# A change to a kernel

A Trainium2 kernel in raw Bass. Each change is traced through the code before it is run; then its result is given, and at the end why.

## The inputs

From the reference program:

~~~python
kernel_name = 'mk_recurrent_d2_jaxref_r8_d492d1'
~~~

The reference program's inputs, by name, type and shape:

~~~text
L0_attn_x: float32 [16, 256, 128]
L0_attn_A: float32 [64, 64]
L0_attn_Bw: float32 [64, 128]
L0_attn_Bb: float32 [64]
L0_attn_Cw: float32 [128, 64]
L0_attn_Cb: float32 [128]
L0_attn_Dw: float32 [128, 128]
L0_attn_Db: float32 [128]
L0_attn_W_ih: float32 [384, 128]
L0_attn_b_ih: float32 [384]
L0_attn_W_hh: float32 [384, 128]
L0_attn_b_hh: float32 [384]
L0_attn_proj_w: float32 [128, 128]
L0_attn_proj_b: float32 [128]
L0_attn_gate_w: float32 [2, 128]
L0_attn_gate_b: float32 [2]
L0_ffn_Wr: float32 [128, 8]
L0_ffn_W1: float32 [8, 128, 512]
L0_ffn_b1: float32 [8, 512]
L0_ffn_W2: float32 [8, 512, 128]
L0_ffn_b2: float32 [8, 128]
L1_attn_wq: float32 [1024, 128]
L1_attn_bq: float32 [1024]
L1_attn_wk: float32 [1024, 128]
L1_attn_bk: float32 [1024]
L1_attn_wv: float32 [1024, 128]
L1_attn_bv: float32 [1024]
L1_attn_wo: float32 [128, 1024]
L1_attn_bo: float32 [128]
L1_ffn_router_w: float32 [160, 128]
L1_ffn_expert_bias: float32 [160]
L1_ffn_w_gate: float32 [160, 64, 128]
L1_ffn_w_down: float32 [160, 128, 64]
L1_ffn_w_gate_shared: float32 [64, 128]
L1_ffn_w_down_shared: float32 [128, 64]
~~~

## The kernel

This version passes the check below. Parts that the changes do not touch are left out, as marked.

~~~python
from contextlib import ExitStack
import numpy as np
import concourse.bass as bass
from concourse import mybir
ALU = mybir.AluOpType
ACT = mybir.ActivationFunctionType
F32 = mybir.dt.float32
BF16 = mybir.dt.bfloat16
I32 = mybir.dt.int32
F32R = mybir.dt.float32r
U8 = mybir.dt.uint8
AX_X = mybir.AxisListType.X
P = 128
B, T = 16, 256
NTOK = B * T
NT = NTOK // P
NG = NTOK // 512
E0, F0 = 8, 512
FC = F0 // P
CAP0 = int(NTOK * 1.25 / E0)
# ... lines 21 to 28 left out
E1, TOPK1, F1 = 160, 8, 64
SLOT_TILES = -(-(NTOK * TOPK1 // P + E1 // 2) // 8) * 8
SLOTS = SLOT_TILES * P
NBODY = SLOT_TILES // 8
HB = B // 2
class Count:
    def __init__(self, sem):
        self.sem, self.n = sem, 0
# ... lines 37 to 40 left out
def build(nc, x, gin_w, half_w, misc_w, cols, rows, b2, w1, b1, w2,
          attn_w, attn_cols, attn_rows, router, router_row, w_gate, w_down, shared_gate, shared_down,
          jcols, sel_w, iotas, out):
    with ExitStack() as ctx:
        def sb(name, shape, dt=F32):
            return ctx.enter_context(nc.sbuf_tensor(name, shape, dt))
        def bank(name):
            return ctx.enter_context(nc.psum_tensor(name, [P, 512], F32))
        def sem(name):
            return ctx.enter_context(nc.semaphore(name))
        x_tok = sb("x_tok", [P, NT, P])
        xn_tok = sb("xn_tok", [P, NT, P])
        xnT = sb("xnT", [P, NTOK])
# ... lines 54 to 66 left out
        def sb(name, shape, dt=F32, stack=layer0):
            return stack.enter_context(nc.sbuf_tensor(name, shape, dt))
# ... lines 69 to 73 left out
        gin = sb("gin", [P, 4, B, T])
        hist_g = sb("hist_g", [P, B, T + 1])
        hist_s = sb("hist_s", [P, B, T + 1])
# ... lines 77 to 99 left out
        scr = hist_g[:, :, :].rearrange("p b t -> p (b t)")
        scr2 = hist_s[:, :, :].rearrange("p b t -> p (b t)")
        layer0.close()
        def sb(name, shape, dt=F32):
            return ctx.enter_context(nc.sbuf_tensor(name, shape, dt))
        def under(name, before, shape, dt):
            with ExitStack() as stack:
                if before:
                    stack.enter_context(nc.sbuf_tensor(name + "_before", [P, before], F32))
                return stack.enter_context(nc.sbuf_tensor(name, shape, dt))
        w_high1 = under("w_high1", NTOK, [P, 2 * HEADS * HD], F32R)
        gate1 = sb("gate1", [P, E1 * F1])
        down_stack = ExitStack()
        down1 = down_stack.enter_context(nc.sbuf_tensor("down1", [P, E1 // 2, P], F32))
        down_stack.close()
        comb = sb("comb", [P, NT, E1])
        place = sb("place", [P, NT, E1])
        w_high0 = under("w_high0", NTOK // 2, [P, 2 * HEADS * HD], F32R)
        att = sb("att", [P, NT, P])
        chosen = att[:, :, :].rearrange("p n d -> p (n d)")[:, 0:NT * E1 // 2].bitcast(BF16) \
            .rearrange("p (n e) -> p n e", e=E1)
# ... lines 121 to 126 stand in the diff
        arows = sb("arows", [P, HEADS * HD + P])
        sg_w = sb("sg_w", [P, F1])
        sd_w = sb("sd_w", [F1, P])
        place8 = sb("place8", [P, NT, TOPK1])
        slot = sb("slot", [P, NT, TOPK1], I32)
        w8 = sb("w8", [P, NT, TOPK1])
        top8 = sb("top8", [P, NT, TOPK1])
        pair_row = sb("pair_row", [1, 4 * P], U8)
        edge = sb("edge", [P, SLOT_TILES])
        iota = sb("iota", [P, P + E1 // 2])
        slot_iota, pair_iota = iota[:, 0:P], iota[:, P:P + E1 // 2]
        jcol = sb("jcol", [P, 4])
        tile_e = sb("tile_e", [P, 4])
        tile_edge = sb("tile_edge", [P, 4])
        tile_u8 = sb("tile_u8", [P, 4], U8)
        rows_g = sb("rows_g", [P, 16, P])
        small = rows_g[:, :, :].rearrange("p n d -> p (n d)")
        rT = small[:, 0:E1]
        cnt_f, cnt_inc, cnt_even, first_odd = (small[:, E1 + E1 // 2 * k:E1 + E1 // 2 * (k + 1)] for k in range(4))
        sel_f = small[:, E1:E1 + 63]
        cnt_i = small[:, 3 * E1:3 * E1 + E1 // 2].bitcast(I32)
# ... lines 148 to 154 left out
        def sb(name, shape, dt=F32, stack=attn_stack):
            return stack.enter_context(nc.sbuf_tensor(name, shape, dt))
# ... lines 157 to 169 left out
        def sb(name, shape, dt=F32):
            return ctx.enter_context(nc.sbuf_tensor(name, shape, dt))
# ... lines 172 to 179 left out
        ps_y = ctx.enter_context(nc.psum_tensor("ps_y", [P, 2, 512], F32))
        ps_t = [bank("ps_t0"), bank("ps_t1")]
        ps_r, ps_n, ps_zv, ps_rows = ps_rec[0], ps_rec[1], ps_t[0], ps_t[1]
        ps_qk, ps_v, ps_s, ps_ctx, ps_o = ps_rec[0], ps_rec[1], ps_up, ps_t[0], ps_t[1]
# ... lines 184 to 257 left out
        w_split = sem("w_split")
        xr_high = sem("xr_high")
        xr_ready = sem("xr_ready")
        qk_high = sem("qk_high")
        q_mm = sem("q_mm")
        qk_ready = sem("qk_ready")
        v_mm = sem("v_mm")
        v_ready = sem("v_ready")
        scores_done = sem("scores_done")
        max_ready = sem("max_ready")
        exp_done = sem("exp_done")
        tr_done = sem("tr_done")
        pt_copied = [sem("pt_copied0"), sem("pt_copied1")]
        pv_done = sem("pv_done")
        normed = sem("normed")
        ctxt_done = sem("ctxt_done")
        ctxT_ready = sem("ctxT_ready")
        out_done = sem("out_done")
        o_evicted = sem("o_evicted")
        weights_done = sem("weights_done")
        acc1_used = sem("acc1_used")
        own_ready = sem("own_ready")
# ... lines 280 to 286 stand in the diff
        x_in, x_turned, xT_ready, up1_done, silu1_done, h_turned, hT_ready, down1_done, y_out, y_stored = (
            [sem(f"{name}{h}") for h in range(2)] for name in
            ("x_in", "x_turned", "xT_ready", "up1_done", "silu1_done", "h_turned", "hT_ready",
             "down1_done", "y_out", "y_stored"))
        recip_done = sem("recip_done")
        xs_dram = nc.dram_tensor("xs_dram", (SLOTS, P), F32, kind="Internal").ap()
        ys_dram = nc.dram_tensor("ys_dram", (SLOTS, P), F32, kind="Internal").ap()
        xs0_dram = nc.dram_tensor("xs0_dram", (SLOTS0 + 2 * NTOK, P), F32, kind="Internal").ap()
        ys0_dram = nc.dram_tensor("ys0_dram", (SLOTS0 + P, P), F32, kind="Internal").ap()
        pair_dram = nc.dram_tensor("pair_dram", (4 * P,), U8, kind="Internal").ap()
        par_dram = nc.dram_tensor("par_dram", (4 * P,), F32, kind="Internal").ap()
        block = ctx.enter_context(nc.Block())
        @block.sync
        def _(sp):
            xd = x.rearrange("(n p) d -> p n d", p=P)
            for c in range(4):
                sp.dma_start(x_tok[:, 8 * c:8 * c + 8, :], xd[:, 8 * c:8 * c + 8, :]).then_inc(x_loaded[c], 16)
            sp.wait_ge(zeros_ready, 1)
            with sp.Fori(0, SLOTS0 // 1024) as i:
                sp.dma_start(xs0_dram[bass.ds(i * 1024, 1024), :].rearrange("(p r) d -> p (r d)", p=P), zeros[:, :]) \
                    .then_inc(zeroed0, 16)
            sp.dma_start(ys0_dram[SLOTS0:, :], zeros[:, 0:P]).then_inc(zeroed0, 16)
            with sp.Fori(0, SLOTS // 1024) as i:
                sp.dma_start(xs_dram[bass.ds(i * 1024, 1024), :].rearrange("(p r) d -> p (r d)", p=P), zeros[:, :]) \
                    .then_inc(zeroed, 16)
            def load_unit(g):
                sp.dma_start(slots0_x[:, :, :], xs0_dram[bass.ds(g * 256, 256), :].rearrange("(s p) d -> p s d", p=P)) \
# ... lines 314 to 317 left out
            sp.sem_inc(y0_stored, 16)
            with sp.Fori(0, UNITS0 * E0) as g:
# ... lines 320 to 322 left out
                sp.dma_start(ys0_dram[bass.ds(g * 256, 256), :].rearrange("(s p) d -> p s d", p=P),
                             slots0_y[:, :, :]).then_inc(y0_stored, 16)
            sp.wait_ge(x1_ready, NG)
            sp.wait_ge(x0_in, 16 * (UNITS0 * E0 + 1))
            for dst, src in ((rT, router), (rrow, router_row), (sg_w[:, :], shared_gate),
                             (sd_w[:, :], shared_down), (aw[:, :, :], attn_w.rearrange("p (k n) -> p k n", k=4)),
# ... lines 329 to 332 left out
            sp.dma_start(gate1[:, :], w_gate).then_inc(experts_loaded, 16)
# ... lines 334 to 339 left out
            sp.wait_ge(weights_done, 2 * 128)
            sp.dma_start(down1[:, :, :], w_down.rearrange("p (k n) -> p k n", n=P)).then_inc(experts_loaded, 16)
            def load_slots(it, h):
                sp.dma_start(slots_x[:, h, :].rearrange("p (s d) -> p s d", d=P),
                             xs_dram[bass.ds(it * 1024 + h * 512, 512), :].rearrange("(s p) d -> p s d", p=P)) \
                    .then_inc(x_in[h], 16)
            for k in range(2):
                sp.wait_ge(scattered[k], 16 * NT * TOPK1 // 2)
            sp.wait_ge(o_evicted, HB)
            for h in range(2):
                load_slots(0, h)
                sp.wait_ge(x_turned[h], 1)
                load_slots(1, h)
                sp.sem_inc(y_stored[h], 16)
            with sp.Fori(0, NBODY) as it:
                for h in range(2):
                    sp.wait_ge(x_turned[h], it + 2)
                    load_slots((it + 2) % NBODY, h)
                for h in range(2):
                    sp.wait_ge(y_out[h], it + 2)
                    sp.dma_start(ys_dram[bass.ds(it * 1024 + h * 512, 512), :].rearrange("(s p) d -> p s d", p=P),
# ... lines 361 to 367 stand in the diff
            for h in range(2):
                sp.wait_ge(x_in[h], 16 * (NBODY + 2))
                sp.wait_ge(y_stored[h], 16 * (NBODY + 1))
        @block.gpsimd
        def _(pool):
            nc.gpsimd.memset(zeros[:, :], 0.0).then_inc(zeros_ready, 1)
            def load_expert(e):
                pool.dma_start(w1_sb[:, e % 2, :], w1[e]).then_inc(w1_loaded[e % 2], 16)
                pool.dma_start(w2_sb[:, e % 2, :, :], w2[e].rearrange("(c p) d -> p c d", p=P)) \
                    .then_inc(w2_loaded[e % 2], 16)
            load_expert(0)
            load_expert(1)
            pool.wait_ge(slots0_ready, 1)
            pool.wait_ge(zeroed0, 16 * (SLOTS0 // 1024 + 1))
            pool.wait_ge(rnn_ready, STEPS_RESIDENT + 1)
            for n in range(NT):
                for k in range(2):
                    if n:
                        pool.wait_ge(scattered0[k], 16 * n)
                    nc.gpsimd.indirect_dma_start(xs0_dram, bass.IndirectOffsetOnAxis(ap=slot_to[:, n, k:k + 1], axis=0),
                                                 xn_tok[:, n, :], None).then_inc(scattered0[k], 16)
# ... lines 389 to 395 left out
            for n in range(NT):
                for k, dst in enumerate((xn_tok, second)):
                    if n:
                        pool.wait_ge(gathered0[k], 16 * n)
                    nc.gpsimd.indirect_dma_start(dst[:, n, :], None, ys0_dram,
                                                 bass.IndirectOffsetOnAxis(ap=slot_from[:, n, k:k + 1], axis=0)) \
# ... lines 402 to 404 left out
            for n in range(NT):
                for k in range(TOPK1):
                    if n or k >= 2:
                        pool.wait_ge(scattered[k % 2], 16 * (n * (TOPK1 // 2) + k // 2))
                    nc.gpsimd.indirect_dma_start(xs_dram, bass.IndirectOffsetOnAxis(ap=slot[:, n, k:k + 1], axis=0),
                                                 xn_tok[:, n, :], None).then_inc(scattered[k % 2], 16)
            for h in range(2):
                pool.wait_ge(y_stored[h], 16 * (NBODY + 1))
            for i in range(NT * TOPK1):
                if i >= 16:
                    pool.wait_ge(acc1_used, i - 15)
                if i >= 3:
                    pool.wait_ge(gathered[(i - 3) % 16], 16 * ((i - 3) // 16 + 1))
                nc.gpsimd.indirect_dma_start(rows_g[:, i % 16, :], None, ys_dram,
                                             bass.IndirectOffsetOnAxis(
# ... lines 420 to 422 left out
        def _(act):
# ... lines 424 to 430 left out
            def layer_norm(layer, scratch):
                for c in range(4):
                    act.wait_ge(centred, 4 * layer + c + 1)
                    nc.scalar.activation(scratch[:, 1024 * c:1024 * c + 1024],
                                         xn_tok[:, 8 * c:8 * c + 8, :].rearrange("p n d -> p (n d)"),
                                         ACT.Square).then_inc(squared, 1)
                act.wait_ge(var_ready, layer + 1)
                nc.scalar.activation(ln_std[:, :], ln_sq[:, :], ACT.Sqrt, bias=eps_col[:, :], scale=1.0 / P) \
                    .then_inc(std_ready, 1)
            layer_norm(0, scr2)
            for g in range(NG):
                act.wait_ge(turned, g + 1)
                nc.scalar.copy(xnT[:, 512 * g:512 * g + 512], ps_t[g % 2][:, :]).then_inc(xnT_ready, 1)
# ... lines 444 to 452 left out
            nc.scalar.activation(gate[:, :, :], gate[:, :, :], ACT.Tanh, scale=0.5).then_inc(exps_ready, 1)
            def step(t):
                act.wait_ge(r_done, t + 1)
                nc.scalar.activation(th_r[:, :], ps_r[:, 0:16], ACT.Tanh, scale=0.5).then_inc(thr_ready, 1)
                act.wait_ge(zv_done, t + 1)
                nc.scalar.activation(th_zv[:, :, :].rearrange("p k b -> p (k b)"), ps_zv[:, 0:32], ACT.Tanh,
                                     scale=0.5).then_inc(thzv_ready, 1)
                act.wait_ge(sumn_ready, t + 1)
                nc.scalar.activation(cand[:, :], sumn[:, :], ACT.Tanh, scale=0.5).then_inc(cand_ready, 1)
# ... lines 462 to 464 left out
            def unit(e, g):
                for j, chunks in enumerate(((0,), (1, 2), (3,), ())):
                    step(STEPS_BEFORE + g * 4 + j)
                    for c in chunks:
# ... lines 469 to 471 left out
                        nc.scalar.activation(h_sb[:, c % 2, :], ps_up[c % 2][:, 0:256], ACT.Gelu,
                                             bias=b1_sb[:, bass.ds(e * 4 + c, 1)]).then_inc(gelu_ready, 1)
# ... lines 474 to 490 left out
            for c in range(4):
                act.wait_ge(acc_final, c + 1)
                nc.scalar.activation(gin[:, 0, :, :].rearrange("p b t -> p (b t)")[:, 1024 * c:1024 * c + 1024],
                                     xn_tok[:, 8 * c:8 * c + 8, :].rearrange("p n d -> p (n d)"), ACT.Tanh, scale=0.5) \
                    .then_inc(silu_th, 1)
            layer_norm(1, att_flat)
            for g in range(NG):
                act.wait_ge(turned, NG + g + 1)
                nc.scalar.copy(xnT[:, 512 * g:512 * g + 512], ps_t[g % 2][:, :]).then_inc(xnT_ready, 1)
# ... lines 500 to 502 left out
            for n in range(NT):
                act.wait_ge(probs1_mm, n + 1)
                nc.scalar.activation(comb[:, n, :], ps_rec[n % 2][:, 0:E1], ACT.Sigmoid).then_inc(probs1_ready, 1)
            def copy_inputs(b, x):
                nc.scalar.activation(xb[:, :], xnT[:, bass.ds((b % B) * T, T)], ACT.Identity).then_inc(xb_ready, 1)
            def inputs_high(b, x):
                nc.scalar.activation(xr[:, 0, :], xnT[:, bass.ds((b % B) * T, T)], ACT.Identity).then_inc(xr_high, 1)
            def qk_out(p, j, x, waits):
                act.wait_ge(q_mm, p + 1 + x)
                if waits:
                    act.wait_ge(scores_done, p * 2 - 2)
                nc.scalar.activation(qT[:, j % 2, 0, :], ps_qk[:, 0:T], ACT.Identity, bias=acols[:, 0, j:j + 1])
                nc.scalar.activation(kT[:, j % 2, 0, :], ps_qk[:, T:2 * T], ACT.Identity, bias=acols[:, 1, j:j + 1]) \
                    .then_inc(qk_high, 1)
            def probs_out(h, waits):
                act.wait_ge(tr_done, h + 1)
                if waits:
                    act.wait_ge(pv_done, h - 1)
                nc.scalar.copy(probsT[:, 1, :, :].rearrange("p c t -> p (c t)"), ps_y[:, 1, :]) \
                    .then_inc(pt_copied[1], 1)
            def ctx_out(p, waits):
                act.wait_ge(ctxt_done, p + 1)
# ... lines 525 to 530 stand in the diff
                    for a in range(2):
                        h = p * 2 + a
                        act.wait_ge(max_ready, h + 1)
                        if not (first and j == 0):
                            act.wait_ge(tr_done, h - 1)
                        for i in range(2):
                            nc.scalar.activation(probs[:, a, i, :], ps_s[a][:, T * i:T * i + T], ACT.Exp,
                                                 bias=negmax[:, a, i:i + 1],
                                                 accum_out=sums[:, j % 4, i, a:a + 1]).then_inc(exp_done, 1)
                        if a == 0:
                            if not (first and j == 0):
                                probs_out(h - 1, not (first and j == 1))
                            if j == PAIRS - 1:
                                copy_inputs(b + 1, x)
                            if not (first and j < 2):
                                ctx_out(p - 2, not (first and j == 2))
# ... lines 547 to 552 stand in the diff
                        act.wait_ge(x_in[h], 16 * (NBODY + 2))
                        act.wait_ge(y_stored[h], 16 * (NBODY + 1))
                inputs_high(b0, x)
                if x:
                    act.wait_ge(q_mm, b0 * PAIRS + 1 + x)
                    nc.scalar.copy(xb[:, :], xnT[:, T * b0:T * b0 + T]).then_inc(xb_ready, 1)
                else:
                    copy_inputs(0, 0)
                qk_out(b0 * PAIRS, 0, x, False)
                attend(b0, x, True)
                with act.Fori(b0 + 1, b0 + HB) as b:
                    attend(b, x, False)
                probs_out((b0 + HB) * HEADS - 1, True)
                for p in (b0 * PAIRS + HB * PAIRS - 2, b0 * PAIRS + HB * PAIRS - 1):
                    ctx_out(p, True)
            attend_half(0, 0)
            for h in range(2):
                act.sem_inc(silu1_done[h], 1)
            act.sem_inc(y_out[0], 1)
            def xT_out(it, h):
                act.wait_ge(x_turned[h], it + 1)
                nc.scalar.copy(slots_xT[:, h, :], ps_rec[h][:, :]).then_inc(xT_ready[h], 1)
            def silu(it, h):
                act.wait_ge(up1_done[h], it + 1)
                act.wait_ge(h_turned[h], it + 1)
                nc.scalar.activation(hid[:, h, :], ps_up[h][:, :], ACT.Silu).then_inc(silu1_done[h], 1)
            for h in range(2):
                xT_out(0, h)
            nc.scalar.activation(ln_std[:, 0:1], ln_std[:, 0:1], ACT.Silu)
            with act.Fori(0, NBODY) as it:
                for h in range(2):
                    silu(it, h)
                for h in range(2):
                    xT_out(it + 1, h)
                act.wait_ge(down1_done[0], it + 1)
                act.wait_ge(y_stored[0], 16 * (it + 1))
                nc.scalar.copy(slots_y[:, 0, :], ps_t[0][:, :]).then_inc(y_out[0], 1)
            for g in range(NG):
                act.wait_ge(shared_mm, g + 1)
# ... lines 592 to 601 stand in the diff
            def turn(g, layer=0):
                pe.wait_ge(xn_ready, 4 * layer + g // 2 + 1)
                if g >= 2:
                    pe.wait_ge(xnT_ready, NG * layer + g - 1)
                for s in range(4):
                    last = nc.tensor.transpose(ps_t[g % 2][:, 128 * s:128 * s + 128], xn_tok[:, 4 * g + s, :], ident)
                last.then_inc(turned, 1)
            turn(0)
            for g in range(NG):
                if g + 1 < NG:
                    turn(g + 1)
                pe.wait_ge(xnT_ready, g + 1)
                for k, dst in enumerate((ps_up[0][:, :], ps_up[1][:, :], ps_y[:, 0, :], ps_y[:, 1, :])):
                    if g:
                        pe.wait_ge(gin_act if k < 2 else gin_dve, 2 * (g - 1) + k % 2 + 1)
                    nc.tensor.matmul(dst, ginw[:, 128 * k:128 * k + 128], xnT[:, 512 * g:512 * g + 512],
                                     start=True, stop=True).then_inc(gin_mm, 1)
                for s in range(4):
                    n = 4 * g + s
                    nc.tensor.matmul(ps_rec[0][:, 10 * n:10 * n + 10], xnT[:, 128 * n:128 * n + 128], rgT,
                                     start=True, stop=False)
# ... lines 623 to 629 left out
            def keep_warm(n):
                for _ in range(n):
                    nc.tensor.matmul(ps_y[:, 1, :], warm_b[:, 0:P], warm_b[:, 0:512], start=True, stop=True)
# ... lines 633 to 673 left out
            def down(g, ep, wbuf, j):
# ... lines 675 to 678 left out
                for s in range(2):
                    last = nc.tensor.matmul(ps_y[:, 0, P * s:P * s + P], h_sb[:, j % 2, P * s:P * s + P],
# ... lines 681 to 693 left out
            pe.wait_ge(gin_act, 2 * NG)
            pe.wait_ge(gin_dve, 2 * NG)
# ... lines 696 to 715 left out
            for n in range(NT):
# ... lines 717 to 723 left out
                nc.tensor.matmul(ps_t[n % 2][:, 0:128], hist_g[:, b, 1 + 128 * h:129 + 128 * h], projT,
                                 start=True, stop=False)
                nc.tensor.matmul(ps_t[n % 2][:, 0:128], ones[0:1, :], rows_sb[0:1, 256:384],
                                 start=False, stop=True).then_inc(y_ready, 1)
            for g in range(NG):
# ... lines 729 to 731 left out
            for n in range(NT):
                pe.wait_ge(xnT_ready, NG + n // 4 + 1)
# ... lines 734 to 761 left out
            def qk_mm(b, j, p, x):
# ... lines 763 to 766 left out
                for k in range(2):
                    cols_k = slice(HEADS * HD * k + P * j, HEADS * HD * k + P * j + P)
# ... lines 769 to 783 left out
            def both_scores(j):
                for i in range(2):
                    for k, (a_, b_) in enumerate(((0, 0), (0, 1), (1, 0))):
                        for a in range(2):
                            rows_a = slice(HD * a, HD * a + HD)
# ... lines 789 to 793 left out
            def turn_probs(h, p, a, waits):
# ... lines 795 to 797 left out
                for kc in range(2):
                    for i in range(2):
                        last = nc.tensor.transpose(ps_y[:, a, T * kc + P * i:T * kc + P * i + P],
# ... lines 801 to 820 left out
            def project(p, j, b_out):
                pe.wait_ge(ctxT_ready, p + 1)
                if j == 0 and b_out is not None:
                    pe.wait_ge(o_evicted, b_out)
# ... lines 825 to 829 left out
            def attend(b, x, first):
                for j in range(PAIRS):
                    p = b * PAIRS + j
                    early = first and j == 0
# ... lines 834 to 837 left out
                    for a in range(2):
                        h = p * 2 + a
                        if not (early and a == 0):
                            turn_probs(h - 1, p - 1 + a, 1 - a, not (first and 2 * j + a - 1 < 2))
                        if not early:
                            values(h - 2, p - 1, (j - 1) % PAIRS, a, x, not (first and j == 1))
                        if a == 0:
                            if not (first and j < 2):
                                turn_ctx(p - 2, p + 1 + x)
                            qk_mm(b + (j + 1) // PAIRS, (j + 1) % PAIRS, p + 1, x)
                        else:
                            v_mm_(b + (j + 1) // PAIRS, (j + 1) % PAIRS, p + 1, x, not (first and j < 2))
                            if not (first and j < 2):
                                jo = (j - 2) % PAIRS
                                project(p - 2, jo, None if first else b)
            def attend_half(b0, x):
# ... lines 854 to 857 left out
                with pe.Fori(b0 + 1, b0 + HB) as b:
                    attend(b, x, False)
                p = (b0 + HB) * PAIRS
# ... lines 861 to 869 left out
            pe.wait_ge(o_evicted, HB)
            pe.wait_ge(v_ready, HB * PAIRS + 1)
            pe.wait_ge(qk_ready, HB * PAIRS + 1)
            for h in range(2):
                pe.sem_inc(h_turned[h], 1)
# ... lines 875 to 882 left out
            def turn_hidden(it, h):
                pe.wait_ge(silu1_done[h], it + 2)
                for s in range(4):
                    last = nc.tensor.transpose(ps_y[:, h, P * s:P * s + P], hid[:, h, P * s:P * s + P], ident)
                last.then_inc(h_turned[h], 1)
            next_word = [pe.alloc_register(f"next_word{h}") for h in range(2)]
            def load_word(it, h):
                pe.reg_load(next_word[h], words[0:1, bass.ds(it * 2 + h, 1)])
# ... lines 891 to 894 left out
            with pe.Fori(0, NBODY) as it:
# ... lines 896 to 898 left out
                    pairs.append([nc.s_assert_within((word // 256 ** s) % 128, 0, E1 // 2 - 1,
                                                     skip_runtime_bounds_check_because="the table holds pairs")
                                  for s in range(4)])
                for h in range(2):
                    pe.wait_ge(xT_ready[h], it + 1)
                    pe.wait_ge(silu1_done[h], it + 1)
                    for s in range(4):
                        last = nc.tensor.matmul(ps_up[h][:, P * s:P * s + P], slots_xT[:, h, P * s:P * s + P],
                                                gate1[:, bass.ds(pairs[h][s] * P, P)], start=True, stop=True)
                    last.then_inc(up1_done[h], 1)
                turn_hidden(it, 0)
                load_word(it + 1, 0)
                turn_slots(it + 1, 0)
                turn_hidden(it, 1)
                load_word(it + 1, 1)
                turn_slots(it + 1, 1)
                for h in range(2):
                    pe.wait_ge(hT_ready[h], it + 1)
                    pe.wait_ge(y_out[h], it + 1)
                    for s in range(4):
                        last = nc.tensor.matmul(ps_t[h][:, P * s:P * s + P], hidT[:, h, P * s:P * s + P],
# ... lines 920 to 946 stand in the diff
            def chain(ins):
                dve.wait_ge(dve_done, steps.raised_by(ins))
            def across(col, shape):
                return col.unsqueeze(len(shape) - 1).to_broadcast(shape)
            V = nc.vector
            chain(V.memset(eps_col[:, :], EPS))
            def layer_norm(layer, scratch):
                for c in range(4):
                    s = slice(8 * c, 8 * c + 8)
                    if layer == 0:
                        dve.wait_ge(x_loaded[c], 16)
                    chain(V.tensor_reduce(ln_sum[:, s], x_tok[:, s, :], AX_X, ALU.add))
                    chain(V.tensor_scalar(ln_mean[:, s], ln_sum[:, s], 1.0 / P, None, ALU.mult))
                    V.tensor_tensor(xn_tok[:, s, :], x_tok[:, s, :], across(ln_mean[:, s], [P, 8, P]), ALU.subtract) \
                        .then_inc(centred, 1)
                for c in range(4):
                    s = slice(8 * c, 8 * c + 8)
                    dve.wait_ge(squared, 4 * layer + c + 1)
                    red = V.tensor_reduce(ln_sq[:, s],
                                          scratch[:, 1024 * c:1024 * c + 1024].rearrange("p (n d) -> p n d", d=P),
                                          AX_X, ALU.add)
# ... lines 968 to 970 left out
                for c in range(4):
                    s = slice(8 * c, 8 * c + 8)
                    V.tensor_tensor(xn_tok[:, s, :], xn_tok[:, s, :], across(ln_rstd[:, s], [P, 8, P]), ALU.mult) \
# ... lines 974 to 982 left out
            for g in range(NG):
                dve.wait_ge(gin_mm, 4 * g + 3)
                V.tensor_scalar(gin[:, 2, 2 * g:2 * g + 2, :], ps_y[:, 0, :].rearrange("p (b t) -> p b t", b=2),
                                gin_bias[:, 2:3], None, ALU.add).then_inc(gin_dve, 1)
                dve.wait_ge(gin_mm, 4 * g + 4)
                V.tensor_scalar(gin[:, 3, 2 * g:2 * g + 2, :], ps_y[:, 1, :].rearrange("p (b t) -> p b t", b=2),
# ... lines 989 to 1048 left out
            dve.sem_inc(y0_out, 1)
# ... lines 1050 to 1070 left out
            def unit(e, g):
# ... lines 1072 to 1075 left out
                V.tensor_tensor(slots0_y[:, :, :], ps_y[:, 0, 0:256].rearrange("p (s d) -> p s d", d=P),
                                b2_sb[:, bass.ds(e * P, P)].unsqueeze(1).to_broadcast([P, 2, P]), ALU.add) \
# ... lines 1078 to 1088 left out
            for n in range(NT):
                dve.wait_ge(y_scaled, n + 1)
                V.scalar_tensor_tensor(out=gin[:, 2, n // 2, 128 * (n % 2):128 * (n % 2) + 128],
                                       in0=ps_t[n % 2][:, 0:128], scalar=gate[:, n, 1:2],
                                       in1=gin[:, 1, n // 2, 128 * (n % 2):128 * (n % 2) + 128],
                                       op0=ALU.mult, op1=ALU.add).then_inc(y_used, 1)
                if n >= NT // 2:
# ... lines 1096 to 1098 left out
                    for m in (2 * n - NT, 2 * n - NT + 1):
                        V.tensor_scalar(xn_tok[:, m, :], xn_tok[:, m, :], w0[:, m, 0:1], None, ALU.mult) \
                            .then_inc(first_scaled, 1)
                    for m in (2 * n - NT, 2 * n - NT + 1):
                        dve.wait_ge(first_scaled, m + 1)
                        last = V.scalar_tensor_tensor(out=xn_tok[:, m, :], in0=second[:, m, :], scalar=w0[:, m, 1:2],
                                                      in1=xn_tok[:, m, :], op0=ALU.mult, op1=ALU.add)
# ... lines 1106 to 1108 left out
            moe = xn_tok[:, :, :].rearrange("p n d -> p (n d)")
            s_all = gin[:, 2, :, :].rearrange("p b t -> p (b t)")
            x_all = x_tok[:, :, :].rearrange("p n d -> p (n d)")
            quarters = [slice(1024 * c, 1024 * c + 1024) for c in range(4)]
# ... lines 1113 to 1119 left out
            dve.wait_ge(x1_ready, NG)
# ... lines 1121 to 1186 left out
                last = V.tensor_reduce(tile_e[:, c:c + 1], junk[:, c % 2, 0:E1 // 2], AX_X, ALU.add)
            chain(last)
            chain(V.tensor_scalar(tile_e[:, :], tile_e[:, :], float(E1 // 2 - 1), None, ALU.min))
            V.tensor_copy(tile_u8[:, :], tile_e[:, :]).then_inc(table_ready, 1)
            for c in range(4):
                last = V.scalar_tensor_tensor(out=junk[:, c % 2, 0:E1 // 2], in0=pair_iota, scalar=tile_e[:, c:c + 1],
                                              in1=first_odd, op0=ALU.is_equal, op1=ALU.mult,
                                              accum_out=tile_edge[:, c:c + 1])
                chain(last)
            V.scalar_tensor_tensor(out=tile_edge[:, :], in0=jcol[:, :], scalar=-float(P), in1=tile_edge[:, :],
                                   op0=ALU.mult, op1=ALU.add).then_inc(table_ready, 1)
            chain(V.tensor_reduce(ln_sum[:, :], top8[:, :, :], AX_X, ALU.add))
            chain(V.tensor_scalar(ln_sum[:, :], ln_sum[:, :], 1e-9, None, ALU.add))
            chain(V.reciprocal(ln_mean[:, :], ln_sum[:, :]))
            def weights_of(n, k):
                if not (isinstance(n, int) and n == 0 and k < 2):
                    dve.wait_ge(weights_done, n * TOPK1 + k - 1)
                V.scalar_tensor_tensor(out=junk[:, k % 2, :], in0=place[:, n, :], scalar=place8[:, n, k:k + 1],
                                       in1=comb[:, n, :], op0=ALU.is_equal, op1=ALU.mult,
                                       accum_out=w8[:, n, k:k + 1]).then_inc(weights_done, 1)
            def add_row(m, t4, k):
# ... lines 1208 to 1219 stand in the diff
                    .then_inc(xr_ready, 1)
            def qk_low(p, j, x):
                dve.wait_ge(qk_high, p + 1 + x)
                for k, dst in enumerate((qT, kT)):
                    last = V.scalar_tensor_tensor(out=dst[:, j % 2, 1, :], in0=ps_qk[:, T * k:T * k + T],
                                                  scalar=acols[:, k, j:j + 1], in1=dst[:, j % 2, 0, :].bitcast(F32),
                                                  op0=ALU.add, op1=ALU.subtract)
                last.then_inc(qk_ready, 1)
            def values_out(p, j, x, waits):
                dve.wait_ge(v_mm, p + 1 + x)
                if waits:
                    dve.wait_ge(pv_done, p * 2 - 2)
                V.tensor_tensor(v_sb[:, j % 2, :, :], ps_v[:, 0:2 * P].rearrange("p (i d) -> p i d", i=2),
                                arows[:, P * j:P * j + P].unsqueeze(1).to_broadcast([P, 2, P]), ALU.add) \
                    .then_inc(v_ready, 1)
            def probs_out(h, waits):
                dve.wait_ge(tr_done, h + 1)
                if waits:
                    dve.wait_ge(pv_done, h - 1)
                V.tensor_copy(probsT[:, 0, :, :].rearrange("p c t -> p (c t)"), ps_y[:, 0, :]).then_inc(pt_copied[0], 1)
            def normalise(p, j, waits):
# ... lines 1241 to 1249 left out
            def output_out(b):
                dve.wait_ge(out_done, b * PAIRS + PAIRS)
                V.tensor_tensor(att[:, bass.ds(b * 2, 2), :], ps_o[:, 0:2 * P].rearrange("p (i d) -> p i d", i=2),
                                arows[:, HEADS * HD:].unsqueeze(1).to_broadcast([P, 2, P]), ALU.add) \
                    .then_inc(o_evicted, 1)
            def attend(b, x, first):
                for j in range(PAIRS):
                    p = b * PAIRS + j
                    for a in range(2):
                        dve.wait_ge(scores_done, p * 2 + a + 1)
                        V.tensor_reduce(negmax[:, a, :], ps_s[a][:, :].rearrange("p (i t) -> p i t", i=2), AX_X,
                                        ALU.max, negate=True).then_inc(max_ready, 1)
                    for k in range(4):
                        if x == 0:
                            weights_of(b * 4 + j // 2, j % 2 * 4 + k)
                        else:
                            add_row(b - HB, j // 2, j % 2 * 4 + k)
                    probs_out(p * 2, not (first and j == 0))
                    qk_low(p + 1, (j + 1) % PAIRS, x)
                    if j == PAIRS - 2:
                        inputs_low(b + 1, x)
# ... lines 1271 to 1276 stand in the diff
                inputs_low(b0, x)
                qk_low(b0 * PAIRS, 0, x)
                values_out(b0 * PAIRS, 0, x, False)
                attend(b0, x, True)
                with dve.Fori(b0 + 1, b0 + HB) as b:
                    attend(b, x, False)
                p = (b0 + HB) * PAIRS
                normalise(p - 1, (p - 1) % PAIRS, True)
                output_out(b0 + HB - 1)
            attend_half(0, 0)
            dve.wait_ge(weights_done, NT * TOPK1)
            chain(V.tensor_tensor(w8[:, :, :], w8[:, :, :], across(ln_mean[:, :], [P, NT, TOPK1]), ALU.mult))
            chain(V.tensor_scalar(w8[:, :, :], w8[:, :, :], 2.5, None, ALU.mult))
            dve.wait_ge(table_loaded, 32)
            chain(V.tensor_copy(edge[0:F1, :], par_row[0:F1, 0:SLOT_TILES]))
            chain(V.tensor_scalar(edge[F1:P, :], par_row[F1:P, 0:SLOT_TILES], -1.0, 0.5, ALU.mult, ALU.add))
            dve.sem_inc(y_out[1], 1)
            with dve.Fori(0, NBODY) as it:
                for h in range(2):
                    V.tensor_tensor(own[:, h, :].rearrange("p (s n) -> p s n", n=P),
                                    slot_iota.unsqueeze(1).to_broadcast([P, 4, P]),
                                    edge[:, bass.ds(it * 8 + h * 4, 4)].unsqueeze(2).to_broadcast([P, 4, P]),
                                    ALU.is_lt).then_inc(own_ready, 1)
                for h in range(2):
                    dve.wait_ge(h_turned[h], it + 2)
                    dve.wait_ge(own_ready, it * 2 + h + 1)
                    V.tensor_tensor(hidT[:, h, :], ps_y[:, h, :], own[:, h, :], ALU.mult).then_inc(hT_ready[h], 1)
                dve.wait_ge(down1_done[1], it + 1)
                dve.wait_ge(y_stored[1], 16 * (it + 1))
# ... lines 1306 to 1323 stand in the diff
    I = {k: np.asarray(v) for k, v in inputs.items()}
    f = np.float32
    def padT(w):
        m = np.zeros((P, P), w.dtype)
        m[:w.shape[1], :w.shape[0]] = w.T
        return m
    wih, whh = I["L0_attn_W_ih"], I["L0_attn_W_hh"]
    gin_w = np.concatenate([wih[0:128].T, wih[128:256].T, padT(I["L0_attn_Bw"]), wih[256:384].T], 1)
    cw = padT(I["L0_attn_Cw"])
    cw[64], cw[65] = I["L0_attn_Cb"], I["L0_attn_Db"]
    half_w = np.concatenate([whh[0:128].T, whh[128:256].T, whh[256:384].T, padT(I["L0_attn_A"]),
                             cw, I["L0_attn_proj_w"].T], 1)
    desc = np.tile(np.arange(8, 0, -1, dtype=f)[None], (P, 1))
    slot_base = np.tile(np.array([e * 2 * CAP0 + k * CAP0 - 1 for k in range(2) for e in range(E0)], f)[None], (P, 1))
    spare = np.array([[SLOTS0 + k * NTOK + n * P + p for n in range(NT) for k in range(2)] for p in range(P)], f)
    misc = np.concatenate([np.eye(P, dtype=f), np.triu(np.ones((P, P), f)), np.ones((P, P), f),
                           I["L0_attn_Dw"].T, desc, I["L0_ffn_Wr"], I["L0_attn_gate_w"].T, slot_base, spare], 1)
    bb = np.zeros((P, 1), f)
    bb[:64, 0] = I["L0_attn_Bb"]
    cols = np.concatenate([I["L0_attn_b_ih"].reshape(3, P).T, I["L0_attn_b_hh"].reshape(3, P).T, bb,
                           np.zeros((P, 1), f)], 1)
    rows = np.concatenate([I["L0_attn_Cb"], I["L0_attn_Db"], I["L0_attn_proj_b"], np.zeros(8, f),
                           I["L0_attn_gate_b"]])[None]
    arrays = {
        "x": I["L0_attn_x"].reshape(NTOK, P), "gin_w": gin_w, "half_w": half_w, "misc_w": misc, "cols": cols,
# ... lines 1349 to 1356 left out
        "w_down": I["L1_ffn_w_down"].reshape(E1 // 2, 2, P, F1).transpose(1, 3, 0, 2).reshape(P, -1),
        "shared_gate": I["L1_ffn_w_gate_shared"].T, "shared_down": I["L1_ffn_w_down_shared"].T,
        "jcols": np.arange(4 * P, dtype=f).reshape(P, 4), "sel_w": np.tile(np.eye(63, dtype=f)[31], (P, 1)),
        "iotas": np.concatenate([np.arange(P, dtype=f)[None] * np.where(np.arange(P) < F1, 1, -1).astype(f)[:, None],
# ... lines 1361 to 1366 left out
    out = nc.dram_tensor("out", (NTOK, P), F32, kind="ExternalOutput").ap()
    build(nc, out=out, **aps)
    r = _run(nc, [arrays], core_ids=[0])
    return r.results[0]["out"].reshape(B, T, P)
~~~

## The check

Each version is built for the chip and then run in the instruction-level simulator with its race detector on. The run must end, and the outputs must be finite and agree with the reference within bounds. A version can fail by a data race, a semaphore race, a deadlock, NaN or inf, wrong values, a read of memory that it has not written, or a refusal by the build. The simulator fills memory that was never written with NaN and refuses most reads of bytes that still belong to an earlier tile.

## Change 1, to the kernel above

~~~diff
--- before.py
+++ after.py
@@ -121,6 +121,7 @@
         att_flat = att[:, :, :].rearrange("p n d -> p (n d)")
         w_qk_high = [w_high0[:, :], w_high1[:, :]]
         hsT = gate1[:, 0:NTOK]
+        th_y = gate1[:, 0:512]
         w_low = under("w_low", 0, [P, 2 * HEADS * HD], F32R)
         aw = sb("aw", [P, 4, HEADS * HD])
         acols = sb("acols", [P, 2, PAIRS])
@@ -280,7 +281,8 @@
         shared_mm = sem("shared_mm")
         shared_ready = sem("shared_ready")
         shared_y = sem("shared_y")
-        y1_ready = sem("y1_ready")
+        y1_filled = sem("y1_filled")
+        y1_part = sem("y1_part")
         y1_silu = sem("y1_silu")
         y1_done = sem("y1_done")
         gathered = [sem(f"gathered{i}") for i in range(16)]
@@ -361,7 +363,7 @@
                                  slots_y[:, h, :].rearrange("p (s d) -> p s d", d=P)).then_inc(y_stored[h], 16)
             outd = out.rearrange("(n p) d -> p n d", p=P)
             for g in range(NG):
-                sp.wait_ge(y1_done, g + 1)
+                sp.wait_ge(y1_done, g + 2)
                 sp.dma_start(outd[:, 4 * g:4 * g + 4, :], x_tok[:, 4 * g:4 * g + 4, :]).then_inc(stored, 16)
             sp.wait_ge(stored, 16 * NG)
             sp.wait_ge(zeroed, 16 * (SLOTS // 1024))
@@ -525,6 +527,11 @@
                 if waits:
                     act.wait_ge(out_done, p)
                 nc.scalar.copy(ctxT[:, :], ps_v[:, T:2 * T]).then_inc(ctxT_ready, 1)
+            def gate_y1(m):
+                act.wait_ge(acc1_used, m * 32)
+                act.wait_ge(y1_done, m)
+                nc.scalar.activation(th_y.rearrange("p (n d) -> p n d", d=P), xn_tok[:, bass.ds(m * 4 - 4, 4), :],
+                                     ACT.Tanh, scale=0.5).then_inc(y1_silu, 1)
             def attend(b, x, first):
                 for j in range(PAIRS):
                     p = b * PAIRS + j
@@ -547,6 +554,8 @@
                             qk_out(p + 1, (j + 1) % PAIRS, x, not (first and j == 0))
                         elif j == PAIRS - 2:
                             inputs_high(b + 1, x)
+                        elif j == 2 and x and not first:
+                            gate_y1(b - HB)
             def attend_half(b0, x):
                 if x:
                     for h in range(2):
@@ -592,10 +601,7 @@
                 nc.scalar.activation(hsT[0:F1, 512 * g:512 * g + 512], ps_y[0:F1, g % 2, :], ACT.Silu) \
                     .then_inc(shared_ready, 1)
             attend_half(HB, 1)
-            for g in range(NG):
-                act.wait_ge(y1_ready, g + 1)
-                nc.scalar.activation(xn_tok[:, 4 * g:4 * g + 4, :], xn_tok[:, 4 * g:4 * g + 4, :], ACT.Silu) \
-                    .then_inc(y1_silu, 1)
+            gate_y1(NG)
         @block.tensor
         def _(pe):
             pe.wait_ge(consts_loaded, 16 * 7)
@@ -920,27 +926,33 @@
                                                 down1[:, :, :].rearrange("p k n -> p (k n)")[
                                                     :, bass.ds(pairs[h][s] * P, P)], start=True, stop=True)
                     last.then_inc(down1_done[h], 1)
+            def shared_down_mm(g):
+                pe.wait_ge(shared_ready, g + 1)
+                if g >= 2:
+                    pe.wait_ge(y1_filled, g - 1)
+                for s in range(4):
+                    n = 4 * g + s
+                    last = nc.tensor.matmul(ps_t[g % 2][:, P * s:P * s + P], hsT[0:F1, P * n:P * n + P], sd_w[:, :],
+                                            start=True, stop=True)
+                last.then_inc(shared_y, 1)
+            for h in range(2):
+                pe.wait_ge(y_out[h], NBODY + 1)
             for g in range(NG):
                 if g >= 2:
                     pe.wait_ge(shared_ready, g - 1)
                 nc.tensor.matmul(ps_y[0:F1, g % 2, :], sg_w[:, :], xnT[:, 512 * g:512 * g + 512],
                                  start=True, stop=True).then_inc(shared_mm, 1)
+                if g:
+                    shared_down_mm(g - 1)
+            shared_down_mm(NG - 1)
             pe.wait_ge(shared_ready, NG)
             for h in range(2):
                 pe.wait_ge(y_stored[h], 16 * (NBODY + 1))
                 pe.wait_ge(xT_ready[h], NBODY + 1)
                 pe.wait_ge(y_out[h], NBODY + 1)
                 pe.wait_ge(x_in[h], 16 * (NBODY + 2))
+            pe.wait_ge(y1_filled, NG)
             attend_half(HB, 1)
-            pe.wait_ge(o_evicted, B)
-            for g in range(NG):
-                if g >= 2:
-                    pe.wait_ge(y1_ready, g - 1)
-                for s in range(4):
-                    n = 4 * g + s
-                    last = nc.tensor.matmul(ps_y[:, g % 2, P * s:P * s + P], hsT[0:F1, P * n:P * n + P], sd_w[:, :],
-                                            start=True, stop=True)
-                last.then_inc(shared_y, 1)
         @block.vector
         def _(dve):
             steps = Count(dve_done)
@@ -1208,12 +1220,24 @@
                 n = m * 4 + t4
                 dve.wait_ge(gathered[(t4 % 2) * 8 + k], 16 * (m * 2 + t4 // 2 + 1))
                 row = rows_g[:, (t4 % 2) * 8 + k, :]
+                if k:
+                    dve.wait_ge(acc1_used, m * 32 + t4 * 8 + k)
+                V.scalar_tensor_tensor(out=xn_tok[:, n, :], in0=row, scalar=w8[:, n, k:k + 1],
+                                       in1=xn_tok[:, n, :], op0=ALU.mult, op1=ALU.add).then_inc(acc1_used, 1)
+            def output_part(m, k):
+                q = bass.ds(m * 4 - 4, 4)
+                th = th_y.rearrange("p (n d) -> p n d", d=P)
                 if k == 0:
-                    V.tensor_scalar(xn_tok[:, n, :], row, w8[:, n, 0:1], None, ALU.mult).then_inc(acc1_used, 1)
+                    dve.wait_ge(y1_silu, m)
+                    V.scalar_tensor_tensor(out=th, in0=th, scalar=1.0, in1=xn_tok[:, q, :],
+                                           op0=ALU.add, op1=ALU.mult).then_inc(y1_part, 1)
+                elif k == 1:
+                    dve.wait_ge(y1_part, m * 2 - 1)
+                    V.tensor_tensor(th, th, att[:, q, :], ALU.mult).then_inc(y1_part, 1)
                 else:
-                    dve.wait_ge(acc1_used, m * 32 + t4 * 8 + k)
-                    V.scalar_tensor_tensor(out=xn_tok[:, n, :], in0=row, scalar=w8[:, n, k:k + 1],
-                                           in1=xn_tok[:, n, :], op0=ALU.mult, op1=ALU.add).then_inc(acc1_used, 1)
+                    dve.wait_ge(y1_part, m * 2)
+                    V.scalar_tensor_tensor(out=x_tok[:, q, :], in0=th, scalar=0.5, in1=x_tok[:, q, :],
+                                           op0=ALU.mult, op1=ALU.add).then_inc(y1_done, 1)
             def inputs_low(b, x):
                 dve.wait_ge(xr_high, b + 1 + x)
                 V.tensor_tensor(xr[:, 1, :], xnT[:, bass.ds((b % B) * T, T)], xr[:, 0, :].bitcast(F32), ALU.subtract) \
@@ -1271,6 +1295,8 @@
                     values_out(p + 1, (j + 1) % PAIRS, x, not (first and j == 0))
                     if j == 1 and not first:
                         output_out(b - 1)
+                    if x and not first and 3 <= j <= 5:
+                        output_part(b - HB, j - 3)
                     if not (first and j == 0):
                         normalise(p - 1, (j - 1) % PAIRS, not (first and j == 1))
             def attend_half(b0, x):
@@ -1306,18 +1332,16 @@
                 V.tensor_copy(slots_y[:, 1, :], ps_t[1][:, :]).then_inc(y_out[1], 1)
             V.tensor_copy(w_qk_high[1], w_qk_high[0]).then_inc(w_split, 1)
             dve.wait_ge(w_split, 2)
+            for g in range(NG):
+                dve.wait_ge(shared_y, g + 1)
+                V.tensor_copy(xn_tok[:, 4 * g:4 * g + 4, :], ps_t[g % 2][:, :].rearrange("p (n d) -> p n d", d=P)) \
+                    .then_inc(y1_filled, 1)
+            dve.wait_ge(y1_filled, NG)
+            dve.sem_inc(y1_done, 1)
             attend_half(HB, 1)
-            for g in range(NG):
-                q = slice(4 * g, 4 * g + 4)
-                dve.wait_ge(shared_y, g + 1)
-                dve.wait_ge(acc1_used, 32 * g + 32)
-                V.tensor_tensor(xn_tok[:, q, :], xn_tok[:, q, :],
-                                ps_y[:, g % 2, :].rearrange("p (n d) -> p n d", d=P), ALU.add).then_inc(y1_ready, 1)
-            for g in range(NG):
-                q = slice(4 * g, 4 * g + 4)
-                dve.wait_ge(y1_silu, g + 1)
-                chain(V.tensor_tensor(xn_tok[:, q, :], xn_tok[:, q, :], att[:, q, :], ALU.mult))
-                V.tensor_tensor(x_tok[:, q, :], x_tok[:, q, :], xn_tok[:, q, :], ALU.add).then_inc(y1_done, 1)
+            dve.wait_ge(o_evicted, B)
+            for k in range(3):
+                output_part(NG, k)
 def kernel(**inputs):
     import concourse.bacc as _bacc
     from concourse.bass_utils import run_bass_kernel_spmd as _run
~~~

### Trace

1. The hunks, in order.
 - `th_y = gate1[:, 0:512]`: a new name inside `hsT`.
 - Semaphores: `y1_ready` goes; `y1_filled` and `y1_part` come.
 - SP: output store g waits `y1_done` at g + 2.
 - ACT: `gate_y1(m)` writes `th_y`; it is called at j == 2 in the second half's loop, and once as `gate_y1(NG)`. The Silu tail is removed.
 - PE: the shared down product moves before the second half, into `ps_t`, with new waits on `y_out` and `y1_filled`. The old tail and its `o_evicted` wait go.
 - DVE: `add_row` always accumulates; `output_part(m, k)` is new; `xn_tok` is filled from `ps_t`; `y1_done` gets one plain increment; the tail is replaced.

2. Who else owns gate1[0:512]? `w_high1` comes from `under(..., NTOK, ...)` at the stack position where gate1 is then placed, so it covers gate1 from column 4096. `hsT` is columns 0 to 4095, so `th_y` meets only `hsT`. `down1` starts after gate1. The space of `th_y` is borrowed, so there is no growth.

3. Can ACT write `th_y` while PE still reads hsT[0:512]? `gate_y1(1)` waits `acc1_used` at 32. Those adds are in DVE's `attend_half(HB, 1)`, after `dve.wait_ge(y1_filled, NG)`. Each fill waits `shared_y` at g + 1, which the last matmul reading `hsT` for that g raises. Semaphores attached to the reads and the copies carry the order through, so all `hsT` reads precede the write.

4. PSUM at the move. `ps_t[0]` last held the expert down product, copied by ACT with `y_out[0]`; `ps_t[1]` was copied by DVE with `y_out[1]`. Each semaphore has one advance increment and NBODY loop increments, so `pe.wait_ge(y_out[h], NBODY + 1)` means both banks are read. For g = 2, `y1_filled` at 1 means the copy of g = 0 left bank 0; for g = 7 the wait is 6, the copy of g = 5 from bank 1. Before attention reuses `ps_t` as `ps_ctx` and `ps_o`, PE waits `y1_filled` at 8. Two engines therefore never share a bank here. Each matmul starts and stops alone in its own columns, so clearing the bank's bits harms no open group.

5. Does the PE order block? It goes sg(0), sg(1), down(0), sg(2), down(1), sg(3), down(2) and so on to sg(7), down(6), down(7). sg(2) needs `shared_ready` 1 and down(0) also needs 1; ACT supplies it after sg(0). down(2) needs `y1_filled` 1, which DVE gives after `shared_y` 1. DVE reaches the fills after its expert loop and `w_split` at 2, and neither depends on the later shared products. At the end, down(7) needs `shared_ready` 8 and `y1_filled` 6. No cycle.

6. Could the fill overwrite `xn_tok` while the scatter still reads it? SP waits both `scattered` counts in full before `load_slots`. The loaded slots feed the expert loop, whose last DVE instruction waits `down1_done[1]`, and DVE fills after that. PE's wait for `x_in` inside `turn_slots` is left out, but SP's own loop shows that `x_turned` paces it. The first read of the filled rows in `add_row` follows `y1_filled` at 8.

7. `add_row` counts. With k = 0 it now reads its row without an `acc1_used` wait, but tile n = 4m + t4 was written only by the fill. For k > 0 the wait m·32 + t4·8 + k covers the previous add into the same tile. Totals are unchanged: 32 per m, 256 in all, so Pool's `i - 15` keeps its meaning.

8. `gate_y1` and `output_part`, m = 1 (b = 9). ACT waits `acc1_used` 32, reached by b = 8, and `y1_done` 1, the plain increment. It reads tiles 0 to 3. DVE at j = 3 waits `y1_silu` 1, at j = 4 `y1_part` 1, at j = 5 `y1_part` 2, and then raises `y1_done` to 2. SP's g = 0 waits 2.
 Middle, m = 4 (b = 12): `acc1_used` 128, `y1_done` 4, tiles 12 to 15, parts 7 and 8.
 Last, m = 8 after the loop: 256 and 8; tiles 28 to 31; parts 15 and 16; `y1_done` 9, which g = 7 waits for. All match.

9. Can ACT and DVE wait on each other? The call at j == 2 stands in the `elif` chain opposite a == 0, so it runs at a == 1, and PAIRS - 2 is 6, so it is not masked. Its sources are adds of the previous b and j = 5 of the previous b, all issued by DVE before the j = 3 that waits for it. The final `gate_y1(NG)` needs only `attend` work. Pool's gathers depend on `y_stored` and `acc1_used`, both ahead.

10. Is `att` ready? Tiles 4m - 4 to 4m - 1 are batches 2m - 2 and 2m - 1. At b = 8 + m, `output_out` has been issued through batch 7 + m; m = 7 needs 13 and has 14. A DVE read after a DVE write needs a wait or an explicit drain, since the Trainium skill's VectorE page says the automatic DRAIN after every DVE op does not make that safe. PE's `project` waits `o_evicted` at b with jo = 0, and DVE's later `output_out` waits `out_done` from that PE work, so batch 13 is finished before b = 15, j = 4. For m = 8 batches 14 and 15 are needed, and `dve.wait_ge(o_evicted, B)` closes it.

11. Reuse of `th_y` and the ambiguity of `y1_done`. ACT's next write waits `y1_done` at m, raised by the third part of m - 1, the last reader. The plain increment follows the wait on `y1_filled`, and part 1's increment needs ACT's wait on value 1 to have passed, so no later increment can stand in for an earlier one.

12. Arithmetic: 0.5·(tanh(y/2) + 1)·y is silu(y), with y the shared output plus the weighted rows, then times `att` and added to `x_tok`. This is the old result, rounding apart. Operands: fp32 in SBUF, and one PSUM input in the fill. Tanh is in the set that holds Exp, per the Trainium skill's ScalarE page.

13. Nothing found fails. The riskiest access is ACT's write of `th_y` over `hsT`, closed by the chain `acc1_used`, `y1_filled`, `shared_y`; the next is the `att` read, closed by `o_evicted` through PE. The forecast is a pass, with the left-out lines as the remaining doubt.

Verdict before the run: it passes the check (chance of passing: 87 in 100).

### Result

The version passed the check. It also gave the right result on a Trainium2 chip.

## Why change 1 passed

A near version read memory that it had not written, or went out of bounds:

~~~text
RuntimeError: Attempt to read data for sbuf tensor w_high1 (id: 48) accessed memory that's potentially conflicting with
  - gate1 (line 104, 
~~~

From that version to this one:

~~~diff
--- before.py
+++ after.py
@@ -122,5 +122,5 @@
         w_qk_high = [w_high0[:, :], w_high1[:, :]]
         hsT = gate1[:, 0:NTOK]
-        th_y = gate1[:, NTOK:NTOK + 512]
+        th_y = gate1[:, 0:512]
         w_low = under("w_low", 0, [P, 2 * HEADS * HD], F32R)
         aw = sb("aw", [P, 4, HEADS * HD])
~~~

The easiest break is where `th_y` lies. `w_high1 = under("w_high1", NTOK, ...)` leaves 4096 fp32 columns before the weights, and `gate1` is then allocated from the same base, so `w_high1` shares `gate1`'s bytes from column 4096 on. `V.tensor_copy(w_qk_high[1], w_qk_high[0])` fills it after the expert loop, for use in the second attention half. `gate_y1` runs inside that half, so a scratch there must avoid those columns.

`th_y = gate1[:, 0:512]` does: it meets only `hsT`. The `hsT` reads are finished, because DVE's `dve.wait_ge(y1_filled, NG)` precedes every `add_row`, and each fill waited `shared_y`. ACT's `act.wait_ge(acc1_used, m * 32)` inherits that order.

The near version had `gate1[:, NTOK:NTOK + 512]`, columns 4096 to 4607, the first 512 columns of `w_high1`. The message names `w_high1` as the tensor read and `gate1` as the conflict. The read is likely a query/key matmul after ACT's Tanh write. The deciding rule, from the code and the message: bytes borrowed under another name must hold nothing still to be read under the first. The near version on a chip: not run.

The trace in hindsight. The forecast was right. Step 2 decided it: it put `hsT` at columns 0 to 4095 and `w_high1` from 4096, so `th_y` meets `hsT` alone; step 3 then ordered those reads before the write. Recounted: 256 adds, part waits 15 and 16, last `y1_done` 9, PE's `y1_filled` wait of 6 before g = 7.

Step 6 leaned on PE's left-out `x_in` wait. The printed `dve.wait_ge(y_stored[1], 16 * (it + 1))` closes it too, since SP raises `y_stored` only after both `scattered` waits. The passing run settles that doubt for this program in the simulator, and the chip result was right as well.

To carry over. When a change takes scratch from a buffer that another tensor was placed under, compute both column ranges from the allocation order and check which of those tensors is still read after the first scratch write. Then find the semaphore chain from the old name's last read to that write.
